# A change to a kernel

A Trainium2 kernel in Tile. Each change is traced through the code before it is run; then its result is given, and at the end why.

## The inputs

The reference program's inputs, by name, type and shape:

~~~text
L0_attn_x: float32 [4, 512, 128]
L0_attn_W_dq: float32 [64, 128]
L0_attn_W_uq: float32 [128, 64]
L0_attn_W_dkv: float32 [64, 128]
L0_attn_W_uk: float32 [128, 64]
L0_attn_W_uv: float32 [128, 64]
L0_attn_W_o: float32 [128, 128]
L0_ffn_router_w: float32 [128, 8]
L0_ffn_w0_kernel: float32 [8, 128, 688]
L0_ffn_w1_kernel: float32 [8, 128, 688]
L0_ffn_wo_kernel: float32 [8, 688, 128]
L1_attn_Wq: float32 [128, 128]
L1_attn_Wk: float32 [128, 128]
L1_attn_Wv: float32 [128, 128]
L1_attn_Wo: float32 [128, 128]
L1_attn_bo: float32 [128]
L1_ffn_Wr1: float32 [128, 32]
L1_ffn_br1: float32 [32]
L1_ffn_Wr2: float32 [32, 8]
L1_ffn_br2: float32 [8]
L1_ffn_Ws1: float32 [128, 512]
L1_ffn_bs1: float32 [512]
L1_ffn_Ws2: float32 [512, 128]
L1_ffn_bs2: float32 [128]
L1_ffn_We1: float32 [8, 128, 512]
L1_ffn_be1: float32 [8, 512]
L1_ffn_We2: float32 [8, 512, 128]
L1_ffn_be2: float32 [8, 128]
~~~

## The kernel

This version passes the check below. Parts that the changes do not touch are left out, as marked.

~~~python
import math
from types import SimpleNamespace
from contextlib import ExitStack
import concourse.bass as bass
import concourse.tile as tile
from concourse import mybir
from concourse.masks import make_identity
from concourse._compat import with_exitstack
F32 = mybir.dt.float32
F32R = mybir.dt.float32r
BF16 = mybir.dt.bfloat16
U32 = mybir.dt.uint32
I32 = mybir.dt.int32
AF = mybir.ActivationFunctionType
ALU = mybir.AluOpType
AX = mybir.AxisListType
P = 128
B, T, C = 4, 512, 128
NQ = T // P
NH, HD = 16, 8
NBLK = 4
SCALE = 1.0 / math.sqrt(HD)
EPS = 1e-5
NE = 8
BIG = 1e30
MASKED = -(2.0**100)
WHOLE = 1.5 * 2.0**23
NG = 4
CAP = 64
SLOTS = NG * CAP
H = 688
NHC = 6
TAIL = H - 5 * P
LAG = 2
I = 512
NIC = I // P
LOW = C // 4
NT = 2 * NQ
NBK = 2 * NT + NE - 1
ORDER = "mmmmmmmaaaaaaaaaa"
HT = 5
def bc(ap, axis, shape):
    return ap.unsqueeze(axis).to_broadcast(shape)
def merge(*streams):
    live = []
    for n, (gen, marks) in enumerate(streams):
        live.append([marks[0][0], n, 0, gen, marks])
    while live:
        it = min(live, key=lambda x: x[:2])
        _, n, k, gen, marks = it
        try:
            next(gen)
        except StopIteration:
            live.remove(it)
            continue
        k += 1
        if k == marks[-1][1] and len(marks[-1]) > 2:
            live.remove(it)
            continue
        for (t0, k0, *_), (t1, k1, *_) in zip(marks, marks[1:]):
            if k <= k1 or (t1, k1) == marks[-1][0:2]:
                it[0] = t0 + (t1 - t0) * (k - k0) / (k1 - k0)
                break
        it[2] = k
@with_exitstack
def macaron_kernel(
    ctx: ExitStack,
    tc: tile.TileContext,
    x_in,
# ... lines 70 to 97 left out
):
    nc = tc.nc
    const = ctx.enter_context(tc.tile_pool(name="const", bufs=1))
    ln = ctx.enter_context(tc.tile_pool(name="ln", bufs=2))
    dram = ctx.enter_context(tc.tile_pool(name="dram", bufs=1, space=bass.MemoryType.DRAM))
    pl = SimpleNamespace()
    def open_pool(stack, name, side="left", psum=False, bufs=1):
        with tc.using_default_side(side):
            kw = {"space": bass.MemoryType.PSUM} if psum else {}
            pool = stack.enter_context(tc.tile_pool(name=name, bufs=bufs, reuse_waits="tile", **kw))
        setattr(pl, name, pool)
    def big_tile(name):
        return pl.big.tile([P, 2, 512], F32, tag="big", name=name)
    def acc_tile(name):
        return pl.acc.tile([P, 512], F32, tag="acc", name=name)
    def raw(ap):
        return ap.bitcast(F32)
# ... lines 115 to 117 left out
    for b in range(B):
        xb = const.tile([P, NQ, C], F32, tag=f"x{b}", name=f"x{b}")
        nc.sync.dma_start(out=xb, in_=x_v[b])
        xs.append(xb)
    rw = const.tile([P, NE], F32, tag="rw", name="rw")
    nc.scalar.dma_start(out=rw, in_=router_w)
    ident = const.tile([P, P], F32, tag="ident", name="ident")
    make_identity(nc, ident)
    ident_h = const.tile([P, P], BF16, tag="ident_h", name="ident_h")
    nc.vector.tensor_copy(ident_h, ident)
    ones_h = const.tile([P, P], BF16, tag="ones_h", name="ones_h")
    nc.vector.memset(ones_h, 1.0)
    upper_h = const.tile([P, P], BF16, tag="upper_h", name="upper_h")
    neg_h = const.tile([P, P], BF16, tag="neg_h", name="neg_h")
    with tc.tile_pool(name="masks", bufs=1) as mp:
        m = mp.tile([P, P], F32, tag="m", name="m_upper")
        nc.gpsimd.memset(m, 1.0)
        nc.gpsimd.affine_select(
            out=m, in_=m, pattern=[[1, P]], compare_op=ALU.is_gt, fill=0.0, base=0, channel_multiplier=-1
        )
        nc.vector.tensor_copy(upper_h, m)
        m = mp.tile([P, P], F32, tag="m2", name="m_neg")
        nc.gpsimd.memset(m, 0.0)
        nc.gpsimd.affine_select(
            out=m, in_=m, pattern=[[-1, P]], compare_op=ALU.is_ge, fill=MASKED, base=0, channel_multiplier=1
        )
        nc.vector.tensor_copy(neg_h, m)
    iota_c = const.tile([P, CAP], F32, tag="iota_c", name="iota_c")
    nc.gpsimd.iota(
        iota_c, pattern=[[1, CAP]], base=0, channel_multiplier=0, allow_small_or_imprecise_dtypes=True
    )
    iota_m = const.tile([P, NE], F32, tag="iota_m", name="iota_m")
    nc.gpsimd.iota(
        iota_m, pattern=[[1, NE]], base=-NE, channel_multiplier=0, allow_small_or_imprecise_dtypes=True
    )
    base_r = const.tile([P, 2 * NG, NE], F32, tag="base_r", name="base_r")
# ... lines 154 to 160 left out
    mhalf = const.tile([P, NQ], F32, tag="mhalf", name="mhalf")
    nc.gpsimd.memset(mhalf, -0.5)
    def load(ap, rows, cols, name):
        t = const.tile([rows, cols], F32, tag=name, name=name)
        nc.scalar.dma_start(out=t, in_=ap)
        return t
    wr1 = load(Wr1, C, LOW, "wr1")
    br1_t = load(br1.rearrange("(p o) -> p o", o=1), LOW, 1, "br1")
    wr2 = const.tile([LOW + 1, NE], F32, tag="wr2", name="wr2")
    nc.scalar.dma_start(out=wr2[0:LOW, :], in_=Wr2)
    nc.scalar.dma_start(out=wr2[LOW : LOW + 1, :], in_=br2.rearrange("(o e) -> o e", o=1))
    b1 = const.tile([P, NE + 1, NIC], F32, tag="b1", name="b1")
    wqk0 = [const.tile([P, 2, C], F32R, tag=f"wqk0_{k}", name=f"wqk0_{k}") for k in range(2)]
    wv0 = const.tile([P, C], F32, tag="wv0", name="wv0")
    wqkv1 = const.tile([P, 3, C], F32, tag="wqkv1", name="wqkv1")
    wo1 = const.tile([P, C], F32, tag="wo1", name="wo1")
    def layernorm(b, name, pool=None):
        st = ln.tile([P, NQ, 6], F32, tag="st", name=f"st_{name}")
        mv = ln.tile([P, NQ, 2], F32, tag="mv", name=f"mv_{name}")
        for t in range(NQ):
            nc.vector.bn_stats(st[:, t, :], xs[b][:, t, :])
            nc.vector.bn_aggr(mv[:, t, :], st[:, t, :])
        var = ln.tile([P, NQ], F32, tag="var", name=f"var_{name}")
        nc.vector.tensor_scalar(var, mv[:, :, 1], EPS, None, ALU.add)
        rstd = ln.tile([P, NQ], F32, tag="rstd", name=f"rstd_{name}")
        nc.gpsimd.tensor_tensor(rstd, var, mhalf, ALU.pow)
        xn = (pool or ln).tile([P, NQ, C], F32, tag="xn", name=f"xn_{name}")
        for t in range(NQ):
            nc.vector.tensor_scalar(
                xn[:, t, :], xs[b][:, t, :], mv[:, t, 0:1], rstd[:, t : t + 1], ALU.subtract, ALU.mult
            )
        return xn
    def transpose_batch(src, name, ps=None):
        ps = acc_tile(f"pst_{name}") if ps is None else ps
        for t in range(NQ):
            nc.tensor.transpose(ps[:, t * P : (t + 1) * P], src[:, t, :], ident)
        return ps
    def split(dst_hi, dst_lo, src, hi_engine="act", lo_engine="dve"):
        if hi_engine == "act":
            nc.scalar.copy(dst_hi, src)
        else:
            nc.vector.tensor_copy(dst_hi, src)
        eng = nc.vector if lo_engine == "dve" else nc.gpsimd
        eng.tensor_tensor(dst_lo, src, raw(dst_hi), ALU.subtract)
    def product3(ps, w_hi, w_lo, x_hi, x_lo, start=True, stop=True):
        nc.tensor.matmul(ps, lhsT=w_hi, rhs=x_hi, start=start, stop=False)
        nc.tensor.matmul(ps, lhsT=w_hi, rhs=x_lo, start=False, stop=False)
        nc.tensor.matmul(ps, lhsT=w_lo, rhs=x_hi, start=False, stop=stop)
    def top2(lg, n, m1, m2, pool, name, again):
        shape = [P, n, NE]
        places = bc(iota_m, 1, shape)
        def tmp(tag, last=NE):
            return pool.tile([P, n, last], F32, tag=tag, name=f"{tag}_{name}")
# ... lines 214 to 240 left out
    def halves(h):
        return (2 * h, 2 * h + 1)
    def layer0():
        def wide(name, dt=F32R):
            return pl.u8.tile([P, 4 * T], dt, tag="u8", name=name)
        def row(name, dt=F32):
            return pl.u2.tile([P, T], dt, tag="u2", name=name)
        def arow(name, dt=F32):
            return pl.ua.tile([P, T], dt, tag="ua", name=name)
        def load_w(e, name):
            r = pl.wr.tile([P, 11 * P], F32, tag="wr", name=f"wr_{name}_{e}")
            tail = r[:, 10 * P : 11 * P].rearrange("p (u c) -> p u c", u=2)
            nc.gpsimd.memset(tail[:, :, TAIL:64], 0.0)
            for u, w in enumerate((w0_kernel, w1_kernel)):
                nc.sync.dma_start(out=r[:, 5 * u * P : 5 * (u + 1) * P], in_=w[e][:, 0 : 5 * P])
                nc.sync.dma_start(out=tail[:, u, 0:TAIL], in_=w[e][:, 5 * P : H])
            w = pl.ws.tile([P, 2, 11, P], F32R, tag="ws", name=f"ws_{name}_{e}")
            dst = w.rearrange("p s k c -> p s (k c)")
            split(dst[:, 0, :], dst[:, 1, :], r)
            return w
        zero = const.tile([P, NH], F32, tag="zero", name="zero")
        nc.vector.memset(zero, 0.0)
        def small_weights():
            def loaded(ap, rows, cols, name):
                t = row(name)[0:rows, 0:cols]
                nc.scalar.dma_start(out=t, in_=ap)
                return t
            def transposed(t, rows, cols, name):
                ps = acc_tile(f"ps_{name}")
                nc.tensor.transpose(ps[0:cols, 0:rows], t, ident[0:rows, 0:rows])
                return ps[0:cols, 0:rows]
            def product(lhsT, rhs, m, n, name, keep=True):
                ps = acc_tile(f"ps_{name}")
                nc.tensor.matmul(ps[0:m, 0:n], lhsT=lhsT, rhs=rhs, start=True, stop=True)
                return kept(ps[0:m, 0:n], m, n, name) if keep else ps[0:m, 0:n]
            def kept(ps, m, n, name):
                t = row(name)[0:m, 0:n]
                nc.vector.tensor_copy(t, ps)
                return t
            R = 64
# ... lines 281 to 313 left out
        def f0_prep(r, h, st):
            name = f"f0_{r}{h}"
            n = 2 * NG
            lg = pl.rt.tile([P, 2, NG, NE], F32, tag="lg", name=f"lg_{name}")
# ... lines 318 to 339 left out
            m12 = pl.rt.tile([P, 2, NG, 2, NE], BF16, tag="m12", name=f"m12_{name}")
# ... lines 341 to 344 left out
            W = NG * 2 * NE
# ... lines 346 to 354 left out
            def tmp(tag):
                return pl.rt.tile([P, n, NE], F32, tag=tag, name=f"{tag}_{name}")
# ... lines 357 to 359 left out
            first_n = pl.rt.tile([P, NG, NE], F32, tag="first_n", name=f"first_n_{name}")
# ... lines 361 to 401 left out
            idx = pl.rt.tile([P, n, 2], U32, tag="idx", bufs=2, name=f"idx_{name}")
            gate = pl.rt.tile([P, n, 2], F32, tag="gate", bufs=2, name=f"gate_{name}")
            rowf = pl.rt.tile([P, n, 2], F32, tag="rowf", name=f"rowf_{name}")
# ... lines 405 to 413 left out
        def f0_main(r, h, st):
            name = f"f0_{r}{h}"
            eo_d = dram.tile([NE * SLOTS, C], F32, tag=f"eo{r}{h}", name=f"eo_{name}")
            st["eo"] = eo_d
            def hidden(e, m, w):
                x_hi, x_lo = (st["xe"][e // 4][:, s, e % 4, :] for s in range(2))
                hT = row(f"hT_{name}_{e}_{m}").rearrange("p (k c) -> p k c", k=2)
                ps = big_tile(f"ps_h_{name}_{e}_{m}").rearrange("p u (k c) -> p u k c", k=2)
                parts = [(u, k, 5 * u + 2 * m + k) for u in range(2) for k in range(2) if 2 * m + k < 5]
                if m == 2:
                    parts.append((0, 1, 10))
                for u, k, at in parts:
                    product3(ps[:, u, k, :], w[:, 0, at, :], w[:, 1, at, :], x_hi, x_lo)
                gl = row(f"gl_{name}_{e}_{m}").rearrange("p (k c) -> p k c", k=2)
                nc.scalar.activation(gl, ps[:, 0], AF.Gelu_apprx_tanh)
                if m < 2:
                    nc.vector.tensor_tensor(hT, gl, ps[:, 1], ALU.mult)
                else:
                    nc.vector.tensor_tensor(hT[:, 0, :], gl[:, 0, :], ps[:, 1, 0, :], ALU.mult)
                    nc.vector.tensor_tensor(
                        hT[0:TAIL, 1, :], gl[0:TAIL, 1, :], ps[64 : 64 + TAIL, 0, 1, :], ALU.mult
                    )
                return hT
            def load_wo(e):
                wo = pl.fw.tile([P, NHC, C], F32, tag="wo", name=f"wo_{name}_{e}")
                full = (NHC - 1) * P
                nc.sync.dma_start(
                    out=wo[:, 0 : NHC - 1, :], in_=wo_kernel[e, 0:full, :].rearrange("(k p) c -> p k c", p=P)
                )
                nc.sync.dma_start(out=wo[0:TAIL, NHC - 1, :], in_=wo_kernel[e, full:H, :])
                return wo
            def outputs(e, m, hT, wo, ps):
                for s in range(2):
                    for k in range(2 * m, 2 * m + 2):
                        K = P if k < NHC - 1 else TAIL
                        nc.tensor.matmul(
                            ps[:, s * C : (s + 1) * C],
                            lhsT=hT[0:K, k % 2, s * P : (s + 1) * P],
                            rhs=wo[0:K, k, :],
                            start=(s == 0 and k == 0),
                            stop=(s == 1 and k == NHC - 1),
                        )
                if m == 2:
                    eo = pl.fw.tile([P, 2, C], F32, tag="eo", name=f"eo_{name}_{e}")
                    nc.scalar.copy(eo.rearrange("p s c -> p (s c)"), ps[:, 0 : 2 * C])
                    nc.sync.dma_start(
                        out=eo_d[e * SLOTS : (e + 1) * SLOTS, :].rearrange("(s p) c -> p s c", p=P), in_=eo
                    )
            waiting = []
            ws_of = {}
            for e in range(NE):
# ... lines 465 to 468 left out
                for m in range(3):
# ... lines 470 to 472 left out
                    if m == 0 and e + 1 < NE:
                        ws_of[e + 1] = load_w(e + 1, name)
                    if len(waiting) > LAG:
                        outputs(*waiting.pop(0))
                    yield
            for it in waiting:
                outputs(*it)
                yield
        def f0_tail(r, h, st):
            name = f"f0_{r}{h}"
            for t in range(2 * NQ):
                i = (t % 2) * NG + t // 2
                y = pl.fw.tile([P, 2, C], F32, tag="y2", bufs=2, name=f"y2_{name}_{t}")
# ... lines 486 to 499 left out
        stacks = [
            [dram.tile([NH * 32, T], F32, tag=f"stack{k}{u}", name=f"stack{k}{u}") for u in range(2)]
            for k in range(2)
        ]
        for k in range(2):
# ... lines 505 to 507 left out
            else:
                one = const.tile([P, 1], F32, tag="row1", name="row1")
# ... lines 510 to 519 left out
        for k in range(2):
            va = pl.attc.tile([P, NQ, NH * 9 + 24], F32, tag=f"va{k}", name=f"va{k}")
# ... lines 522 to 524 left out
        mp = pl.attc.tile([P, NQ, 4, 32], F32R, tag="mpad", name="mpad")
# ... lines 526 to 558 left out
        def att_load(b, blk, st):
            both = []
            for k in range(2):
                t = arow(f"s{k}_{b}_{blk}", F32R)
                nc.gpsimd.dma_start(out=t, in_=stacks[k][b % 2][blk * P : (blk + 1) * P, :])
                both.append(t)
            st[blk] = both
        def quadrant(i):
            return slice(32 * i, 32 * i + 32)
        def maxima(b, blk, st):
            q, k = st[blk]
            name = f"m_{b}_{blk}"
            mneg = pl.att.tile([P, NQ, 4], F32, tag="mneg", name=f"mneg_{name}")
# ... lines 572 to 604 left out
        def attend(b, blk, st):
# ... lines 606 to 610 left out
            def scores(kcs, pair):
# ... lines 612 to 625 left out
                es = pl.att.tile([P, 2, T], F32, tag="es", bufs=4, name=f"es_{name}_{kcs[0]}_{pair}")
# ... lines 627 to 639 left out
            def values(kcs, es):
                for kc in kcs:
                    q0 = kc * P
                    for i in range(4):
                        at = 9 * (4 * blk + i)
                        nc.tensor.matmul(
                            po[quadrant(i), q0:T],
                            lhsT=va[:, kc, at : at + 32],
                            rhs=es[i // 2][:, i % 2, at_of[kc] : at_of[kc] + T - q0],
                            start=(kc == 0),
                            stop=(kc == NQ - 1),
                        )
# ... lines 652 to 669 left out
            rec = pl.att.tile([P, NQ, 4, 1], F32, tag="rec", name=f"rec_{name}")
            nc.vector.reciprocal(rec, pv[:, :, :, 0:1])
            y = pl.att.tile([P, NQ, 32], F32, tag="y", name=f"y_{name}")
# ... lines 673 to 709 left out
    def layer1():
        WB = I + NIC
        def bank(tag, name):
            pool, tag, bufs = psum_of[tag]
            return getattr(pl, pool).tile([P, 512], F32, tag=tag, bufs=bufs, name=name)
        def iota(shape, pattern, base, mult, tag):
            t = pl.p1.tile(shape, F32, tag=tag, name=tag)
            nc.gpsimd.iota(
                t, pattern=pattern, base=base, channel_multiplier=mult, allow_small_or_imprecise_dtypes=True
            )
            return t
# ... lines 721 to 724 left out
        tiles = iota([P, NT, 2], [[1, NT], [0, 2]], 0, 0, "tiles")
        which = iota([P, NT, 2], [[0, NT], [1, 2]], 1, 0, "which")
        spare_p = iota([P, NBK], [[P, NBK]], (NT - NBK) * P, 1, "spare_p")
        below = pl.p1.tile([P, NE, NE], F32, tag="below", name="below")
# ... lines 729 to 739 left out
        def l1_setup():
            w1_d = dram.tile([NE, P, WB], F32, tag="w1_d", name="w1_d")
# ... lines 742 to 745 left out
            w2 = pl.m1c.tile([P, NE + 1, NIC, C], F32, tag="w2", name="w2")
            wsh = pl.m1c.tile([P, 2, I], F32R, tag="wsh", name="wsh")
            wsr = pl.u2.tile([P, I], F32, tag="u2", name="wsr")
# ... lines 749 to 753 left out
            b2 = pl.m1c.tile([NE + 1, C], F32, tag="b2", name="b2")
            bsr = pl.m1c.tile([NE + 1, C], F32, tag="bsr", name="bsr")
# ... lines 756 to 760 left out
            b2p = pl.m1c.tile([3, NE + 1, C], BF16, tag="b2p", name="b2p")
            for k in range(3):
                bh = pl.m1c.tile([NE + 1, C], BF16, tag=f"bh{k}", name=f"bh{k}")
# ... lines 764 to 769 left out
        def f1_prep(n, h, st):
            name = f"f1_{n}{h}"
            lg = pl.p1.tile([P, NT, NE], F32, tag="lg", name=f"lg_{name}")
            xn_d = dram.tile([NT * P, C], F32, tag=f"xn{n}{h}", name=f"xn_{name}")
            st["xnT"] = []
            for i, b in enumerate(halves(h)):
# ... lines 776 to 781 left out
                xnT = pl.p1.tile([P, T], F32, tag="xnT", bufs=4, name=f"xnT_{name}_{i}")
# ... lines 783 to 786 left out
                rT = pl.p1.tile([LOW + 1, T], F32, tag="rT", name=f"rT_{name}_{i}")
                nc.gpsimd.memset(rT[LOW : LOW + 1, :], 1.0)
                nc.scalar.activation(rT[0:LOW, :], ps[0:LOW, :], AF.Relu, bias=br1_t)
                ps = bank("r", f"ps_r2_{name}_{i}")
# ... lines 791 to 802 left out
            m12 = pl.p1.tile([P, NT, 2, NE], BF16, tag="m12", name=f"m12_{name}")
            m1, m2 = m12[:, :, 0, :], m12[:, :, 1, :]
            prob = top2(lg, NT, m1, m2, pl.p1, name, again=False)
            yield
            W = NT * 2 * NE
# ... lines 808 to 824 left out
            total = pl.p1.tile([P, NE, 1], F32, tag="total", name=f"total_{name}")
# ... lines 826 to 828 left out
            sq = pl.p1.tile([P, NE, NE], F32, tag="sq", name=f"sq_{name}")
# ... lines 830 to 832 left out
            nblk = pl.p1.tile([P, NE], F32, tag="nblk", name=f"nblk_{name}")
            nc.vector.tensor_reduce(nblk.unsqueeze(2), sq, AX.X, ALU.add)
            nc.vector.tensor_tensor(sq, below, bc(nblk, 1, [P, NE, NE]), ALU.mult)
            ahead = pl.p1.tile([P, NE], F32, tag="ahead", name=f"ahead_{name}")
            nc.vector.tensor_reduce(ahead.unsqueeze(2), sq, AX.X, ALU.add)
            of = pl.p1.tile([1, NBK, NE], BF16, tag="of", name=f"of_{name}")
            nc.vector.tensor_tensor(
                of, bc(step_p[0:1, :], 2, [1, NBK, NE]), bc(ahead[0:1, :], 1, [1, NBK, NE]), ALU.is_ge
            )
            be = pl.p1.tile([1, NBK, 1], F32, tag="be", name=f"be_{name}")
            nc.vector.tensor_reduce(be, of, AX.X, ALU.add)
            bei = pl.p1.tile([1, NBK], I32, tag="bei", bufs=2, name=f"bei_{name}")
            nc.vector.tensor_scalar(bei.unsqueeze(2), be, 1.0, None, ALU.subtract)
            st["be"] = bei
            yield
            pos = pl.p1.tile([P, NT * 2, NE], F32, tag="pos", name=f"pos_{name}")
# ... lines 849 to 855 left out
            rowf = pl.p1.tile([P, NT * 2, 1], F32, tag="rowf", name=f"rowf_{name}")
            nc.vector.tensor_reduce(rowf, pos, AX.X, ALU.add)
            blk = pl.p1.tile([P, NT * 2, 1], F32, tag="blk", name=f"blk_{name}")
            nc.vector.tensor_scalar(blk, rowf, 0.5 - P / 2, 1.0 / P, ALU.add, ALU.mult)
            nc.vector.tensor_scalar(blk, blk, WHOLE, None, ALU.add)
            nc.vector.tensor_scalar(blk, blk, WHOLE, None, ALU.subtract)
            place = pl.p1.tile([P, NT * 2, 1], F32, tag="place", name=f"place_{name}")
            nc.vector.scalar_tensor_tensor(place, blk, -float(P), rowf, ALU.mult, ALU.add)
            yield
            shape = [P, NT * 2, NBK]
            a = pl.p1.tile(shape, BF16, tag="a", name=f"a_{name}")
            nc.vector.tensor_tensor(a, blk.to_broadcast(shape), bc(iota_b, 1, shape), ALU.is_equal)
            a2 = pl.p1.tile([P, NT * 2, 3, NBK], BF16, tag="a2", name=f"a2_{name}")
            nc.vector.tensor_scalar(a2[:, :, 0, :], a, part, None, ALU.mult)
            for u, what in enumerate((tiles, which)):
                nc.vector.tensor_tensor(
                    a2[:, :, 1 + u, :], a, what.rearrange("p t s -> p (t s)").unsqueeze(2).to_broadcast(shape), ALU.mult
                )
            r = pl.p1.tile([P, NT * 2, P], BF16, tag="r", name=f"r_{name}")
            shape = [P, NT, P]
            for k in range(2):
                nc.vector.tensor_tensor(
                    r[:, k * NT : (k + 1) * NT, :],
                    bc(iota_p, 1, shape),
                    place[:, k * NT : (k + 1) * NT, :].to_broadcast(shape),
                    ALU.is_equal,
                )
                yield
            pt = bank("r", f"pt_{name}")
            for g in range(NT * 2):
                nc.tensor.matmul(
                    pt[:, 0 : 3 * NBK],
                    lhsT=r[:, g, :],
                    rhs=a2[:, g].rearrange("p u b -> p (u b)"),
# ... lines 890 to 892 left out
            tokf = pl.p1.tile([P, 3, NBK], F32, tag="tokf", name=f"tokf_{name}")
            nc.vector.tensor_copy(tokf, pt[:, 0 : 3 * NBK].rearrange("p (u b) -> p u b", u=3))
            toki = pl.p1.tile([P, NBK], U32, tag="toki", bufs=2, name=f"toki_{name}")
            nc.vector.scalar_tensor_tensor(toki, tokf[:, 1, :], float(P), tokf[:, 0, :], ALU.mult, ALU.add)
            to = pl.p1.tile([P, NBK], U32, tag="to", bufs=2, name=f"to_{name}")
            spare, which_f = (pl.p1.tile([P, NBK], F32, tag=f"to{k}", name=f"to{k}_{name}") for k in range(2))
            nc.vector.scalar_tensor_tensor(spare, tokf[:, 2, :], 0.0, spare_p, ALU.is_equal, ALU.mult)
            nc.vector.scalar_tensor_tensor(which_f, tokf[:, 2, :], float(NT * P), toki, ALU.mult, ALU.add)
            nc.vector.scalar_tensor_tensor(to, which_f, float((NBK - NT) * P), spare, ALU.add, ALU.add)
            st["to"] = to
            st["tok"] = toki
            st["xn"] = xn_d
            yield
            shape = [P, NT, NE]
            d = pl.p1.tile(shape, F32, tag="d", name=f"d_{name}")
            nc.vector.tensor_tensor(d, m2, m1, ALU.subtract)
            nc.vector.tensor_tensor(d, d, prob, ALU.mult)
            gate = pl.p1.tile([P, NT, 2], F32, tag="gate", bufs=2, name=f"gate_{name}")
            g1, g2 = gate[:, :, 0:1], gate[:, :, 1:2]
            nc.vector.tensor_reduce(g2, d, AX.X, ALU.add)
            nc.scalar.activation(g2, g2, AF.Exp, scale=0.5)
            nc.vector.tensor_scalar(g1, g2, 1.0, None, ALU.add)
            nc.vector.reciprocal(g1, g1)
            nc.vector.tensor_tensor(g2, g2, g1, ALU.mult)
            nc.vector.tensor_scalar(gate, gate, 0.5, None, ALU.mult)
            st["gate"] = gate
            yield
        def f1_shared(n, b, xnT):
            x2 = [pl.m1.tile([P, T], F32R, tag=f"x2{s}", bufs=1, name=f"x2{s}_{n}_{b}") for s in range(2)]
            split(*x2, xnT)
            hT = []
            for k in range(NIC):
# ... lines 925 to 927 left out
                hT.append(pl.m1.tile([P, T], F32, tag="hT", bufs=HT, name=f"hTs_{n}_{b}_{k}"))
# ... lines 929 to 945 left out
        def f1_main(n, h, st):
            name = f"f1_{n}{h}"
            y_d = dram.tile([(NBK + 2 * NT) * P, C], F32, tag=f"y{n}{h}", name=f"y_{name}")
            st["y"] = y_d
            FOUR = 4
            def gather(q):
                xe = pl.m1.tile([P, FOUR, C], F32, tag="xe", name=f"xe_{name}_{q}")
                m = min(FOUR, NBK - q * FOUR)
                for j in range(m):
                    k = q * FOUR + j
                    nc.gpsimd.indirect_dma_start(
                        out=xe[:, j, :],
                        out_offset=None,
                        in_=st["xn"],
                        in_offset=bass.IndirectOffsetOnAxis(ap=st["tok"][:, k : k + 1], axis=0),
                    )
                ps = bank("x", f"ps_xe_{name}_{q}")
                for j in range(m):
                    nc.tensor.transpose(ps[:, j * P : (j + 1) * P], xe[:, j, :], ident)
                xeT = pl.m1.tile([P, FOUR, P], F32, tag="xeT", name=f"xeT_{name}_{q}")
                nc.scalar.copy(
                    xeT[:, 0:m, :], ps[:, 0 : m * P].rearrange("p (j c) -> p j c", c=P)
                )
                return xeT
            def hidden(k, xeT):
                ps = bank("h", f"ps_h_{name}_{k}")
                wb = pl.m1.tile([P, WB], F32, tag="wb", bufs=4, name=f"wb_{name}_{k}")
                e = nc.sync.value_load(st["be"][0:1, k : k + 1], min_val=0, max_val=NE - 1)
                nc.sync.dma_start(out=wb, in_=w.w1_d[bass.ds(e, 1)].rearrange("a p c -> (a p) c"))
                for c in range(NIC):
                    nc.tensor.matmul(
                        ps[:, c * P : (c + 1) * P],
                        lhsT=wb[:, c * P : (c + 1) * P],
                        rhs=xeT[:, k % FOUR, :],
                        start=True,
                        stop=True,
                    )
                hT = pl.m1.tile([P, T], F32, tag="hT", bufs=HT, name=f"hT_{name}_{k}").rearrange(
                    "p (c s) -> p c s", c=NIC
                )
                for c in range(NIC):
                    nc.scalar.activation(
                        hT[:, c, :], ps[:, c * P : (c + 1) * P], AF.Silu, bias=wb[:, I + c : I + c + 1]
                    )
                return hT
            def outputs(k, hT):
                q, j = divmod(k, FOUR)
                m = min(FOUR, NBK - q * FOUR)
                if j == 0:
                    st["po"] = bank("y", f"ps_y_{name}_{q}")
                ps = st["po"]
                e = nc.tensor.value_load(st["be"][0:1, k : k + 1], min_val=0, max_val=NE - 1)
                for c in range(NIC):
                    nc.tensor.matmul(
                        ps[:, j * C : (j + 1) * C],
                        lhsT=hT[:, c, :],
                        rhs=w.w2[:, bass.ds(e, 1), c, :].rearrange("p a c -> p (a c)"),
                        start=(c == 0),
                        stop=False,
                    )
                nc.tensor.matmul(
                    ps[:, j * C : (j + 1) * C],
                    lhsT=ones_h[0:3, :],
                    rhs=w.b2p[:, bass.ds(e, 1), :].rearrange("p a c -> p (a c)"),
                    start=False,
                    stop=True,
                )
                if j == m - 1:
                    y = pl.m1.tile([P, FOUR, C], F32, tag="y", name=f"y_{name}_{q}")
                    nc.scalar.copy(y[:, 0:m, :], ps[:, 0 : m * C].rearrange("p (j c) -> p j c", c=C))
                    for i in range(m):
                        put = nc.gpsimd.indirect_dma_start(
                            out=y_d,
                            out_offset=bass.IndirectOffsetOnAxis(ap=st["to"][:, k - j + i : k - j + i + 1], axis=0),
                            in_=y[:, i, :],
                            in_offset=None,
                        )
                        tc.declare_no_dep(put.ins, group=f"y_{name}", reason="rows of their own")
                        tc.add_to_no_dep_group(f"y_{name}", put.ins)
            waiting = []
            xeT = gather(0)
            for k in range(NBK):
                if k % FOUR == 0:
                    now = xeT
                    if k + FOUR < NBK:
                        xeT = gather(k // FOUR + 1)
                waiting.append((k, hidden(k, now)))
                if len(waiting) > LAG:
                    outputs(*waiting.pop(0))
                yield
            for it in waiting:
                outputs(*it)
            yield
        def f1_tail(n, b, st):
            y = pl.m1.tile([P, 2, NQ, C], F32, tag="y2", bufs=2, name=f"y2_{n}{b}")
            y_v = st["y"][NBK * P :, :].rearrange("(s t p) c -> s p t c", s=2, p=P)
            for s in range(2):
                nc.sync.dma_start(out=y[:, s], in_=y_v[s][:, NQ * (b % 2) : NQ * (b % 2) + NQ, :])
            for t in range(NQ):
                xt = xs[b][:, t, :]
                for s in range(2):
                    nc.vector.scalar_tensor_tensor(
                        xt, y[:, s, t, :], st["gate"][:, NQ * (b % 2) + t, s : s + 1], xt, ALU.mult, ALU.add
                    )
                yield
            if n == 1:
                nc.sync.dma_start(out=out_v[b], in_=xs[b])
        NR = T // 16
        diags = SimpleNamespace()
        def att_consts():
            diags.k = pl.a1.tile([P, NR, 16 * NH], F32, tag="kd", name="kd")
            diags.q = pl.a1.tile([P, 2, NR // 2, 2 * NH], F32, tag="qd", name="qd")
            diags.v = pl.a1.tile([P, 8 * HD, 2 * NR], F32, tag="vd", name="vd")
            nc.gpsimd.memset(diags.q, 0.0)
            nc.gpsimd.memset(diags.k, 0.0)
            nc.gpsimd.memset(diags.v, 0.0)
        def attention(b):
            xn = layernorm(b, f"a1_{b}", pl.a1)
            ps = bank("a", f"pst_a1_{b}")
            for t in range(NQ):
                nc.tensor.transpose(ps[:, t * P : (t + 1) * P], xn[:, t, :], ident)
            xnT = pl.a1.tile([P, T], F32, tag="xnTa", name=f"xnT_a1_{b}")
            nc.scalar.copy(xnT, ps)
            yield
            q_d, k_d = (dram.tile([T, C], F32, tag=f"{k}{b}", name=f"{k}_d{b}") for k in "qk")
            v_d = dram.tile([C, T], F32, tag=f"v{b}", name=f"v_d{b}")
            qk = pl.a1.tile([P, 2, NQ, C], F32, tag="qk", name=f"qk_{b}")
            for m in range(2):
                ps = bank("a", f"ps_qk_{b}_{m}")
                for t in range(2):
                    at = (2 * m + t) * P
                    nc.tensor.matmul(
                        ps[:, t * 2 * C : (t + 1) * 2 * C],
                        lhsT=xnT[:, at : at + P],
                        rhs=wqkv1[:, 0:2, :].rearrange("p k c -> p (k c)"),
                        start=True,
# ... lines 1082 to 1084 left out
            for k, d in enumerate((q_d, k_d)):
                nc.sync.dma_start(out=d.rearrange("(t p) c -> p t c", p=P), in_=qk[:, k])
            ps = bank("a", f"ps_v1_{b}")
            nc.tensor.matmul(ps, lhsT=wqkv1[:, 2, :], rhs=xnT, start=True, stop=True)
            vT = pl.a1.tile([P, T], F32, tag="vT", name=f"vT_{b}")
            nc.scalar.copy(
                vT.rearrange("p (c r m) -> p c r m", r=NR, m=2), ps.rearrange("p (r m c) -> p c r m", r=NR, m=2)
            )
            nc.sync.dma_start(out=v_d, in_=vT)
            yield
            for c in range(16):
                nc.sync.dma_start(
                    out=diags.k[8 * c : 8 * c + 8, :, NH * c : NH * (c + 1)],
                    in_=k_d.rearrange("(r c) (d h) -> c d r h", c=16, d=HD)[c],
                )
            for u in range(2):
                nc.sync.dma_start(
                    out=diags.q[:, u, :, NH * u : NH * (u + 1)],
                    in_=q_d.rearrange("(u r c) (d h) -> u c d r h", u=2, c=16, d=HD)[u].rearrange(
                        "c d r h -> (c d) r h"
                    ),
                )
            yield
            es = []
            for m in range(2):
                ps = bank("a", f"ps_s1_{b}_{m}")
                for j in range(2):
                    for u in range(2):
                        for i in range(4):
                            r = 4 * (2 * m + j) + i
                            nc.tensor.matmul(
                                ps[32 * i : 32 * i + 32, j * 256 : (j + 1) * 256],
                                lhsT=diags.q[:, u, r, :],
                                rhs=diags.k[:, u * NR // 2 + r, :],
                                start=(u == 0),
                                stop=(u == 1),
                            )
                shape = [P, T // NH, NH]
                mx = pl.a1.tile([P, T // NH, 1], F32, tag="mx1", bufs=2, name=f"mx1_{b}_{m}")
                psn = ps.rearrange("p (g k) -> p g k", k=NH)
                nc.vector.tensor_reduce(mx, psn, AX.X, ALU.max)
                e = pl.a1.tile(shape, F32, tag="e", bufs=3, name=f"e_{b}_{m}")
                nc.vector.tensor_tensor(e, psn, mx.to_broadcast(shape), ALU.subtract)
                nc.scalar.activation(e, e, AF.Exp, scale=SCALE)
                sm = pl.a1.tile([P, T // NH, 1], F32, tag="sm1", bufs=2, name=f"sm1_{b}_{m}")
                nc.vector.tensor_reduce(sm, e, AX.X, ALU.add)
                nc.vector.reciprocal(sm, sm)
                nc.vector.tensor_tensor(e, e, sm.to_broadcast(shape), ALU.mult)
                es.append(e.rearrange("p g k -> p (g k)"))
                yield
            for c in range(8):
                nc.sync.dma_start(
                    out=diags.v[NH * c : NH * (c + 1), HD * c : HD * (c + 1), :],
                    in_=v_d.rearrange("(h d) (c x) -> c h d x", d=HD, c=8)[c],
                )
            yT = pl.a1.tile([P, T], F32, tag="yT", name=f"yT_{b}")
            for m, e in enumerate(es):
                ps = bank("a", f"ps_eT_{b}_{m}")
                for i in range(4):
                    nc.tensor.transpose(ps[:, i * P : (i + 1) * P], e[:, i * P : (i + 1) * P], ident)
                eT = pl.a1.tile([P, T], F32, tag="eT", bufs=2, name=f"eT_{b}_{m}")
                nc.scalar.copy(eT, ps)
                ps = bank("a", f"ps_o1_{b}_{m}")
                pso = ps.rearrange("p (j u m x) -> p j m u x", j=2, u=2, m=2)
                vd = diags.v.rearrange("p x (u r m) -> p m r u x", u=2, m=2)
                for j in range(2):
                    for half in range(2):
                        for i in range(4):
                            at = (2 * j + half) * P + 32 * i
                            nc.tensor.matmul(
                                pso[32 * i : 32 * i + 32, j, half],
                                lhsT=eT[:, at : at + 32],
                                rhs=vd[:, half, 4 * (2 * m + j) + i],
                                start=True,
                                stop=True,
                            )
                o = pl.a1.tile([P, T], F32, tag="o", bufs=2, name=f"o_{b}_{m}")
                nc.scalar.copy(o, ps)
                yield
                ps = bank("a", f"ps_oT_{b}_{m}")
                for i in range(4):
                    nc.tensor.transpose(ps[:, i * P : (i + 1) * P], o[:, i * P : (i + 1) * P], ident)
                to = yT.rearrange("p (h u j i) -> p u j i h", u=2, j=4, i=4)
                of = ps.rearrange("p (j w i u h) -> p w u j i h", j=2, w=2, i=4, u=2)
                for u in range(2):
# ... lines 1170 to 1172 left out
            for t in range(NQ):
                at = slice(t * C, (t + 1) * C)
                nc.tensor.matmul(ps[:, at], lhsT=yT[:, at], rhs=wo1, start=True, stop=False)
                nc.tensor.matmul(ps[:, at], lhsT=ones_h[0:3, :], rhs=w.b2p[:, NE, :], start=False, stop=True)
            nc.vector.tensor_tensor(xs[b], xs[b], ps.rearrange("p (t c) -> p t c", c=C), ALU.add)
            yield
        return SimpleNamespace(
            prep=f1_prep,
            main=f1_main,
            shared=f1_shared,
            tail=f1_tail,
            attention=attention,
            att_consts=att_consts,
            setup=l1_setup,
        )
    def span(gen, *marks):
        return gen, marks
    def run(*gens):
        for g in gens:
            for _ in g:
                pass
    right = ExitStack()
    open_pool(right, "p1", side="right")
    open_pool(right, "m1c", side="right")
    ps_left, ps_right = ExitStack(), ExitStack()
    open_pool(ps_left, "big", psum=True, bufs=3)
    open_pool(ps_right, "acc", side="right", psum=True, bufs=2)
    psum_of["r"] = "acc", "acc", 2
    ffn0, att0 = ExitStack(), ExitStack()
    for name, bufs in (("wr", 1), ("ws", 2), ("fw", 2), ("rt", 1), ("u8", 4), ("u2", 11)):
        open_pool(ffn0, name, bufs=bufs)
    for name, bufs in (("ua", 9), ("att", 2), ("attc", 1)):
        open_pool(att0, name, bufs=bufs)
    l0 = layer0()
    fst = {(r, h): {} for r in range(4) for h in range(2)}
    def prep(r, h):
        yield from (l0.prep if r < 2 else l1.prep)(r % 2, h, fst[r, h])
    def main(r, h):
        yield from (l0.main if r < 2 else l1.main)(r % 2, h, fst[r, h])
    def tail(r, h):
        yield from l0.tail(r, h, fst[r, h])
    def tail1(n, b):
        yield from l1.tail(n, b, fst[2 + n, b // 2])
    def shared(n, b):
        yield from l1.shared(n, b, fst[2 + n, b // 2]["xnT"][b % 2])
    run(prep(0, 0))
    l1 = layer1()
    def attention(h):
        first, second = (l1.attention(b) for b in halves(h))
        for gen, steps in ((first, 3), (second, 2), (first, 2), (second, 1), (first, None), (second, None)):
            while steps is None or steps > 0:
                if next(gen, 0) == 0:
                    break
                steps = None if steps is None else steps - 1
                yield
    merge(
        span(main(0, 0), (0, 0), (56, 26)),
        span(prep(0, 1), (4, 0), (40, 12)),
        span(l0.small_weights(), (6, 0), (30, 8)),
        span(main(0, 1), (56, 0), (90, 14), (165, 26)),
        span(tail(0, 0), (56.5, 0), (64, 4)),
        span(l0.att_prep(0, l0.ast[0]), (65, 0), (78, 5)),
        span(l0.att_prep(1, l0.ast[1]), (80, 0), (100, 5)),
        span(l0.att_main((0, 1)), (85, 0), (165, 140)),
        span(l1.setup(), (100, 0), (101, 1)),
        span(tail(0, 1), (166, 0), (174, 4)),
        span(prep(1, 0), (168, 0), (185, 12)),
        span(l0.att_prep(2, l0.ast[2]), (180, 0), (190, 5)),
        span(l0.att_prep(3, l0.ast[3]), (195, 0), (220, 5)),
        span(main(1, 0), (185, 0), (245, 26)),
        span(l0.att_main((2, 3)), (200, 0), (280, 140)),
        span(tail(1, 0), (246, 0), (250, 4)),
        span(prep(2, 0), (251, 0), (268, 10)),
    )
    att0.close()
# ... lines 1248 to 1250 left out
    psum_of.update(h=("hy", "h", 1), y=("hy", "y", 1), x=("acc", "acc", 2))
    open_pool(right, "m1", side="right")
    l1a0 = main(2, 0)
    merge(
        span(prep(1, 1), (0, 0), (20, 12)),
        span(l1a0, (0, 0), (25, 12, "pause")),
        span(main(1, 1), (22, 0), (75, 26)),
        span(tail(1, 1), (77, 0), (85, 4)),
    )
    ffn0.close()
    ps_left.close()
    open_pool(ps_left, "late", psum=True)
    psum_of.update(h=("late", "h", 2), y=("late", "y", 2), a=("hy", "h", 1), x=("hy", "y", 1))
    att1 = ExitStack()
    open_pool(att1, "a1")
    l1.att_consts()
    run(l1a0, shared(0, 0), shared(0, 1))
    run(prep(2, 1), tail1(0, 0), tail1(0, 1), attention(0))
    run(shared(0, 2), shared(0, 3), main(2, 1), tail1(0, 2), tail1(0, 3), prep(3, 0), attention(1))
    run(prep(3, 1), shared(1, 0), shared(1, 1), main(3, 0), tail1(1, 0), tail1(1, 1))
    run(main(3, 1), shared(1, 2), shared(1, 3), tail1(1, 2), tail1(1, 3))
    for stack in (att1, right, ps_left, ps_right):
        stack.close()
_INS = [
# ... lines 1275 to 1280 left out
_OUTS = [((B, T, C), "float32")]
def kernel(**inputs):
    import numpy as _np
    import concourse.bacc as _bacc
    import concourse.tile as _tile
    from concourse import mybir as _mybir
    from concourse.bass_utils import run_bass_kernel_spmd as _run
    nc = _bacc.Bacc("TRN2", target_bir_lowering=False, num_devices=1)
    arrays, args = {}, []
    for name in _INS:
        a = _np.ascontiguousarray(inputs[name])
        arrays[f"in_{name}_dram"] = a
        args.append(nc.dram_tensor(f"in_{name}_dram", a.shape, _mybir.dt.from_np(a.dtype), kind="ExternalInput").ap())
    for i, (shape, dtype) in enumerate(_OUTS):
        dt = _mybir.dt.from_np(_np.dtype(dtype))
        args.append(nc.dram_tensor(f"out_{i}_dram", shape, dt, kind="ExternalOutput").ap())
    with _tile.TileContext(nc, schedule_with_timeline_sim=True) as tc:
        macaron_kernel(tc, *args)
    r = _run(nc, [arrays], core_ids=[0])
    got = tuple(r.results[0][f"out_{i}_dram"] for i in range(len(_OUTS)))
    return got[0]
~~~

## The check

Each version is built for the chip and then run in the instruction-level simulator with its race detector on. The run must end, and the outputs must be finite and agree with the reference within bounds. A version can fail by a data race, a semaphore race, a deadlock, NaN or inf, wrong values, a read of memory that it has not written, or a refusal by the build. The simulator fills memory that was never written with NaN and refuses most reads of bytes that still belong to an earlier tile. Tile gives a tile its slot at its first write; tiles of one tag take their slots in the order in which the code first writes them, while other ready work may be reordered; a deadlock over slots is found when the kernel is built.

## Change 1, to the kernel above

~~~diff
--- before.py
+++ after.py
@@ -1,6 +1,6 @@
 import math
 from types import SimpleNamespace
-from contextlib import ExitStack
+from contextlib import ExitStack, nullcontext
 import concourse.bass as bass
 import concourse.tile as tile
 from concourse import mybir
@@ -39,6 +39,7 @@
 NBK = 2 * NT + NE - 1
 ORDER = "mmmmmmmaaaaaaaaaa"
 HT = 5
+NWB = 4
 def bc(ap, axis, shape):
     return ap.unsqueeze(axis).to_broadcast(shape)
 def merge(*streams):
@@ -883,7 +884,7 @@
                 yield
             pt = bank("r", f"pt_{name}")
             for g in range(NT * 2):
-                nc.tensor.matmul(
+                st["routed"] = nc.tensor.matmul(
                     pt[:, 0 : 3 * NBK],
                     lhsT=r[:, g, :],
                     rhs=a2[:, g].rearrange("p u b -> p (u b)"),
@@ -967,11 +968,15 @@
                     xeT[:, 0:m, :], ps[:, 0 : m * P].rearrange("p (j c) -> p j c", c=P)
                 )
                 return xeT
+            wbs = {}
+            def load_w(k):
+                if k < NBK:
+                    wbs[k] = pl.m1.tile([P, WB], F32, tag="wb", bufs=NWB, name=f"wb_{name}_{k}")
+                    e = nc.sync.value_load(st["be"][0:1, k : k + 1], min_val=0, max_val=NE - 1)
+                    nc.sync.dma_start(out=wbs[k], in_=w.w1_d[bass.ds(e, 1)].rearrange("a p c -> (a p) c"))
             def hidden(k, xeT):
                 ps = bank("h", f"ps_h_{name}_{k}")
-                wb = pl.m1.tile([P, WB], F32, tag="wb", bufs=4, name=f"wb_{name}_{k}")
-                e = nc.sync.value_load(st["be"][0:1, k : k + 1], min_val=0, max_val=NE - 1)
-                nc.sync.dma_start(out=wb, in_=w.w1_d[bass.ds(e, 1)].rearrange("a p c -> (a p) c"))
+                wb = wbs.pop(k)
                 for c in range(NIC):
                     nc.tensor.matmul(
                         ps[:, c * P : (c + 1) * P],
@@ -987,6 +992,7 @@
                     nc.scalar.activation(
                         hT[:, c, :], ps[:, c * P : (c + 1) * P], AF.Silu, bias=wb[:, I + c : I + c + 1]
                     )
+                load_w(k + NWB)
                 return hT
             def outputs(k, hT):
                 q, j = divmod(k, FOUR)
@@ -1023,7 +1029,10 @@
                         tc.declare_no_dep(put.ins, group=f"y_{name}", reason="rows of their own")
                         tc.add_to_no_dep_group(f"y_{name}", put.ins)
             waiting = []
+            for k in range(NWB):
+                load_w(k)
             xeT = gather(0)
+            yield
             for k in range(NBK):
                 if k % FOUR == 0:
                     now = xeT
@@ -1037,7 +1046,7 @@
                 outputs(*it)
             yield
         def f1_tail(n, b, st):
-            y = pl.m1.tile([P, 2, NQ, C], F32, tag="y2", bufs=2, name=f"y2_{n}{b}")
+            y = pl.m1.tile([P, 2, NQ, C], F32, tag="y2", name=f"y2_{n}{b}")
             y_v = st["y"][NBK * P :, :].rearrange("(s t p) c -> s p t c", s=2, p=P)
             for s in range(2):
                 nc.sync.dma_start(out=y[:, s], in_=y_v[s][:, NQ * (b % 2) : NQ * (b % 2) + NQ, :])
@@ -1053,12 +1062,13 @@
         NR = T // 16
         diags = SimpleNamespace()
         def att_consts():
-            diags.k = pl.a1.tile([P, NR, 16 * NH], F32, tag="kd", name="kd")
-            diags.q = pl.a1.tile([P, 2, NR // 2, 2 * NH], F32, tag="qd", name="qd")
+            diags.k = [pl.a1.tile([P, NR, 16 * NH], F32, tag=f"kd{u}", name=f"kd{u}") for u in range(2)]
+            diags.q = [pl.a1.tile([P, 2, NR // 2, 2 * NH], F32, tag=f"qd{u}", name=f"qd{u}") for u in range(2)]
             diags.v = pl.a1.tile([P, 8 * HD, 2 * NR], F32, tag="vd", name="vd")
-            nc.gpsimd.memset(diags.q, 0.0)
-            nc.gpsimd.memset(diags.k, 0.0)
-            nc.gpsimd.memset(diags.v, 0.0)
+            for d in (diags.k[0], diags.q[0], diags.v, diags.k[1], diags.q[1]):
+                flat = d.rearrange("p a b c -> p (a b c)") if len(d.shape) == 4 else d.rearrange("p a b -> p (a b)")
+                for at in range(0, flat.shape[1], 1024):
+                    nc.vector.memset(flat[:, at : at + 1024], 0.0)
         def attention(b):
             xn = layernorm(b, f"a1_{b}", pl.a1)
             ps = bank("a", f"pst_a1_{b}")
@@ -1086,7 +1096,7 @@
                 nc.sync.dma_start(out=d.rearrange("(t p) c -> p t c", p=P), in_=qk[:, k])
             ps = bank("a", f"ps_v1_{b}")
             nc.tensor.matmul(ps, lhsT=wqkv1[:, 2, :], rhs=xnT, start=True, stop=True)
-            vT = pl.a1.tile([P, T], F32, tag="vT", name=f"vT_{b}")
+            vT = pl.a1.tile([P, T], F32, tag="o", name=f"vT_{b}")
             nc.scalar.copy(
                 vT.rearrange("p (c r m) -> p c r m", r=NR, m=2), ps.rearrange("p (r m c) -> p c r m", r=NR, m=2)
             )
@@ -1094,15 +1104,21 @@
             yield
             for c in range(16):
                 nc.sync.dma_start(
-                    out=diags.k[8 * c : 8 * c + 8, :, NH * c : NH * (c + 1)],
+                    out=diags.k[b % 2][8 * c : 8 * c + 8, :, NH * c : NH * (c + 1)],
                     in_=k_d.rearrange("(r c) (d h) -> c d r h", c=16, d=HD)[c],
                 )
             for u in range(2):
                 nc.sync.dma_start(
-                    out=diags.q[:, u, :, NH * u : NH * (u + 1)],
+                    out=diags.q[b % 2][:, u, :, NH * u : NH * (u + 1)],
                     in_=q_d.rearrange("(u r c) (d h) -> u c d r h", u=2, c=16, d=HD)[u].rearrange(
                         "c d r h -> (c d) r h"
                     ),
+                )
+            yield
+            for c in range(8):
+                nc.sync.dma_start(
+                    out=diags.v[NH * c : NH * (c + 1), HD * c : HD * (c + 1), :],
+                    in_=v_d.rearrange("(h d) (c x) -> c h d x", d=HD, c=8)[c],
                 )
             yield
             es = []
@@ -1114,8 +1130,8 @@
                             r = 4 * (2 * m + j) + i
                             nc.tensor.matmul(
                                 ps[32 * i : 32 * i + 32, j * 256 : (j + 1) * 256],
-                                lhsT=diags.q[:, u, r, :],
-                                rhs=diags.k[:, u * NR // 2 + r, :],
+                                lhsT=diags.q[b % 2][:, u, r, :],
+                                rhs=diags.k[b % 2][:, u * NR // 2 + r, :],
                                 start=(u == 0),
                                 stop=(u == 1),
                             )
@@ -1123,7 +1139,7 @@
                 mx = pl.a1.tile([P, T // NH, 1], F32, tag="mx1", bufs=2, name=f"mx1_{b}_{m}")
                 psn = ps.rearrange("p (g k) -> p g k", k=NH)
                 nc.vector.tensor_reduce(mx, psn, AX.X, ALU.max)
-                e = pl.a1.tile(shape, F32, tag="e", bufs=3, name=f"e_{b}_{m}")
+                e = pl.a1.tile(shape, F32, tag="e", bufs=2, name=f"e_{b}_{m}")
                 nc.vector.tensor_tensor(e, psn, mx.to_broadcast(shape), ALU.subtract)
                 nc.scalar.activation(e, e, AF.Exp, scale=SCALE)
                 sm = pl.a1.tile([P, T // NH, 1], F32, tag="sm1", bufs=2, name=f"sm1_{b}_{m}")
@@ -1132,12 +1148,7 @@
                 nc.vector.tensor_tensor(e, e, sm.to_broadcast(shape), ALU.mult)
                 es.append(e.rearrange("p g k -> p (g k)"))
                 yield
-            for c in range(8):
-                nc.sync.dma_start(
-                    out=diags.v[NH * c : NH * (c + 1), HD * c : HD * (c + 1), :],
-                    in_=v_d.rearrange("(h d) (c x) -> c h d x", d=HD, c=8)[c],
-                )
-            yT = pl.a1.tile([P, T], F32, tag="yT", name=f"yT_{b}")
+            yT = pl.a1.tile([P, T], F32, tag="xnTa", name=f"yT_{b}")
             for m, e in enumerate(es):
                 ps = bank("a", f"ps_eT_{b}_{m}")
                 for i in range(4):
@@ -1158,7 +1169,7 @@
                                 start=True,
                                 stop=True,
                             )
-                o = pl.a1.tile([P, T], F32, tag="o", bufs=2, name=f"o_{b}_{m}")
+                o = pl.a1.tile([P, T], F32, tag="o", name=f"o_{b}_{m}")
                 nc.scalar.copy(o, ps)
                 yield
                 ps = bank("a", f"ps_oT_{b}_{m}")
@@ -1217,12 +1228,13 @@
         yield from l1.shared(n, b, fst[2 + n, b // 2]["xnT"][b % 2])
     run(prep(0, 0))
     l1 = layer1()
-    def attention(h):
+    def attention(h, st):
         first, second = (l1.attention(b) for b in halves(h))
-        for gen, steps in ((first, 3), (second, 2), (first, 2), (second, 1), (first, None), (second, None)):
+        for gen, steps in ((first, 4), (second, 3), (first, None), (second, None)):
             while steps is None or steps > 0:
-                if next(gen, 0) == 0:
-                    break
+                with tc.issue_after(st["routed"].ins) if steps is None else nullcontext():
+                    if next(gen, 0) == 0:
+                        break
                 steps = None if steps is None else steps - 1
                 yield
     merge(
@@ -1253,7 +1265,7 @@
     l1a0 = main(2, 0)
     merge(
         span(prep(1, 1), (0, 0), (20, 12)),
-        span(l1a0, (0, 0), (25, 12, "pause")),
+        span(l1a0, (0, 0), (25, 13, "pause")),
         span(main(1, 1), (22, 0), (75, 26)),
         span(tail(1, 1), (77, 0), (85, 4)),
     )
@@ -1263,12 +1275,21 @@
     psum_of.update(h=("late", "h", 2), y=("late", "y", 2), a=("hy", "h", 1), x=("hy", "y", 1))
     att1 = ExitStack()
     open_pool(att1, "a1")
+    run(l1a0, shared(0, 0), shared(0, 1))
+    run(prep(2, 1))
+    l1b0 = main(2, 1)
+    next(l1b0)
+    run(tail1(0, 0), tail1(0, 1))
     l1.att_consts()
-    run(l1a0, shared(0, 0), shared(0, 1))
-    run(prep(2, 1), tail1(0, 0), tail1(0, 1), attention(0))
-    run(shared(0, 2), shared(0, 3), main(2, 1), tail1(0, 2), tail1(0, 3), prep(3, 0), attention(1))
-    run(prep(3, 1), shared(1, 0), shared(1, 1), main(3, 0), tail1(1, 0), tail1(1, 1))
-    run(main(3, 1), shared(1, 2), shared(1, 3), tail1(1, 2), tail1(1, 3))
+    run(attention(0, fst[2, 1]))
+    run(shared(0, 2), shared(0, 3), l1b0, tail1(0, 2), tail1(0, 3), prep(3, 0))
+    l1a1 = main(3, 0)
+    next(l1a1)
+    run(attention(1, fst[3, 0]))
+    run(prep(3, 1))
+    l1b1 = main(3, 1)
+    run(shared(1, 0), shared(1, 1), l1a1, tail1(1, 0), tail1(1, 1))
+    run(shared(1, 2), shared(1, 3), l1b1, tail1(1, 2), tail1(1, 3))
     for stack in (att1, right, ps_left, ps_right):
         stack.close()
 _INS = [
~~~

### Trace

1. Hunks in order.
 - The import of `nullcontext`, and the constant `NWB = 4`.
 - `st["routed"]` keeps the last routing matmul of `f1_prep`.
 - `load_w(k)` takes over the `wb` tile, its `value_load` and its DMA. `hidden` pops it and then calls `load_w(k + NWB)`.
 - `f1_main` preloads four weights, gathers, and yields once more.
 - Tag `y2` in `m1` goes from 2 slots to 1.
 - `diags.k` and `diags.q` become pairs, and the memsets move from gpsimd to vector in runs of 1024.
 - `vT` takes tag `o` (1 slot), `yT` takes tag `xnTa` (1 slot), `e` goes from 3 slots to 2.
 - The `diags.v` load moves ahead of the scores, with one more yield.
 - `attention(h, st)` has new step counts and `tc.issue_after`.
 - The pause mark goes from 12 to 13. The final runs are reordered, with early `next(l1b0)` and `next(l1a1)`.

2. Weight ring. `NBK` = 2*8+8-1 = 23. The preamble makes `wb` 0..3 in four slots. At k=0, `wbs.pop(0)` feeds four matmuls and four bias reads, and then `load_w(4)` takes the slot that those reads free. At k=11 tile 11 is popped and 15 is loaded. At k=18 tile 22 is loaded; at k=19 `if k < NBK` is false for 23. k=22 pops the last tile. Is any tile popped before it is loaded? No: tile k is loaded either in the preamble or at k-4. The new DMA is traced after all reads of the old tile, so the slot wait points backwards only.

3. Register and data for the load. `e = nc.sync.value_load(st["be"][0:1, k : k + 1], ...)` is on the queue that issues the DMA and is used in the next line. `st["be"]` is set in `f1_prep`, and each main is first advanced after its prep: `prep(2, 0)` ends in the first merge (its marks have no pause), `prep(2, 1)` ends before `next(l1b0)`, `prep(3, 0)` before `next(l1a1)`, and `prep(3, 1)` before `l1b1` runs. `w.w1_d` comes from setup in the first merge, as before.

4. Pause. Before, twelve yields meant that k=0..11 were done. Now the preamble takes one and k=0..11 take twelve, and `(25, 13, "pause")` stops at the same place. Tiles 12..15 are in flight in `m1`, which stays open past `ffn0.close()`. The half-filled `st["po"]` of q=2 is in pool `hy`, exactly as before, and `gather(4)` at k=12 takes `hy`/`y` after outputs 10 and 11, which need only already computed `hT`. The retargeting of banks sees the same state.

5. Early gather of `main(2, 1)`. `gather(0)` writes `xe`, bank `x` = `("hy","y",1)`, and `xeT`. The bank is copied out within the call, so nothing in it is held over the attention. Only `xeT` and four `wb` tiles are held, and attention uses neither tag. Is either tag wanted by code run in between? `tail1` uses `y2` and `shared` uses `x2` and `hT` as far as printed (part of `f1_shared` is left out). `prep(3, 1)`, run between `next(l1a1)` and the rest of `l1a1`, uses `p1` and bank `r`. No cycle appears.

6. Two-slot results of prep. `bei`, `toki`, `to` and `gate` have two slots. `prep(3, 0)` reuses those of (2,0), whose main and `tail1(0, 0..1)` come earlier. `prep(3, 1)` reuses those of (2,1), whose `l1b0` and `tail1(0, 2..3)` come earlier. The four `xnT` slots go the same way: `shared(0, 2)` and `shared(0, 3)` precede `prep(3, 1)`.

7. Order of the data in `xs`. `tail1(0, 0)`, `tail1(0, 1)`, `attention(0)`, `prep(3, 0)` keep that order. `tail1(0, 2..3)`, `attention(1)`, `prep(3, 1)` do too. The early `next` calls only read `xn_d`, which prep wrote. `y2` with one slot: four reads per s precede the next tail's DMA, so it costs only overlap.

8. Yields in `attention(b)`: 1 after xnT, 2 after v_d, 3 after k and q, 4 after v, 5 and 6 after each `es`, 7 and 8 after each `o`, then the end. The first batch takes 4 steps, so kd0, qd0 and vd are loaded. The second takes 3, so kd1 and qd1 are loaded, but not vd. The first runs to the end and reads vd; then the second writes vd at its step 4. Could the second overwrite vd too early? Its write is traced after the first's matmuls and Tile orders it behind those reads. Copies `diags.k[b % 2]` alternate, and the DMA and the matmul use the same index.

9. Tag `xnTa`, one slot: xnT of b=0, xnT of b=1, yT of b=0, yT of b=1. The last printed reader of the second xnT is `ps_v1`, before yield 2, so yT of b=0 can take the slot. Tag `o`: vT0, vT1, o_0, o_1, then those of b=1. vT1 is read by its DMA to `v_d` before yield 2, and each `o` by the four transposes after its yield, before the next `o`. Sizes agree: all are `[P, T]` F32. Tag `e`: e0 and e1 of the first are both consumed before the second's e0, because the first finishes alone. The old interleaving needed the third slot; the new one does not.

10. Memsets. `diags.k[u]` has 3 dims and flattens to 32*256 = 8192, eight runs. `diags.q[u]` has 4 dims and flattens to 1024, one run. `diags.v` is 64*64 = 4096, four runs. All bytes are zeroed before the diagonal DMAs, so no NaN stands off the diagonal. VectorE may write fp32 SBUF. `att_consts()` is now later, but still before `attention(0)`, its first user.

11. `issue_after`. The edges go from attention's TensorE instructions back to the routing matmul of `fst[2, 1]` or `fst[3, 0]`. Both preps have been run by then, and `for g in range(NT * 2)` always sets the key. Does that matmul wait on anything in the attention it precedes? `prep(2, 1)` handles batches 2 and 3, and `prep(3, 0)` needs only `attention(0)`. All its slots free through earlier code. The edge is backward and adds no cycle.

12. Space per partition, printed tiles only, in the last phase.
 - const: about 15392.
 - ln: 2*2240 = 4480.
 - p1: about 21248, of which xnT 8192, r 4096, a2 2208, rT 2048.
 - m1c: 18432+4096+512+512+2304+768 = 26624.
 - m1: x2 4096, hT 10240, xe 2048, xeT 2048, wb 4*2080 = 8320, y 2048, y2 4096, together 32896.
 - a1: kd 65536, qd 8192, vd 16384, xn 2048, xnTa 2048, qk 4096, o 2048, mx1 and sm1 512, e 4096, eT 4096, together 109056.

 The sum is 209696. The Trainium skill (SBUF — State Buffer) gives about 208 KiB usable, which leaves about 3,100 B. The left-out lines hold at least `iota_b`, `iota_p`, `step_p` and the temporaries of `top2`. The visible uses suggest small tiles of 32 to 512 B, so a fit is likely but cannot be shown in full. Growth over the passing version is 36864 - 12288 = 24576. The earlier ffn0 phase shrinks by the 4096 of `y2`.

13. PSUM. No pool changes: `hy`, `late` (2+2) and `acc` (2) remain. Attention's single bank `a` is read out before each next tile in every printed place. With the two batches less interleaved, no tile of one batch is held in the bank while the other starts.

14. Weighing. No race, stale read or slot cycle follows from the printed lines. The riskiest new access is yT in the slot of the second xnT, closed by `ps_v1` being that tile's last printed reader before yield 2. The remaining doubt is the SBUF total of step 12, which would show as a refusal by the build. The forecast is a pass.

Verdict before the run: it passes the check (chance of passing: 80 in 100).

### Result

The version passed the check.

## Why change 1 passed

A near version deadlocked:

~~~text
DeadlockException: Deadlock detected!
Tile x20_1_3_11299 (needed by I-11301, InstTensorCopy from kernel.py::201) is waiting for a slot of tag 'x20' of pool 'm1' (bufs=1); all of that tag's slots are held by x20_1_2_11253.
Tile wb_f1_10_4_10315 (needed by I-10325, InstDMACopy from kernel.py::976) is waiting for a slot of tag 'wb' of pool 'm1' (bufs=4); all of that tag's slots are held by wb_f1_11_0_10129, wb_f1_11_1_10140, wb_f1_11_2_10151, wb_f1_11_3_10162.
Tile xeT_f1_10_1_10303 (needed by I-10304, InstTensorCopy from kernel.py::967) is waiting for a slot of tag 'xeT' of pool 'm1' (bufs=1); all of that tag's slots are held by xeT_f1_11_0_10191.
[cut]
~~~

From that version to this one:

~~~diff
--- before.py
+++ after.py
@@ -1289,5 +1289,4 @@
     run(prep(3, 1))
     l1b1 = main(3, 1)
-    next(l1b1)
     run(shared(1, 0), shared(1, 1), l1a1, tail1(1, 0), tail1(1, 1))
     run(shared(1, 2), shared(1, 3), l1b1, tail1(1, 2), tail1(1, 3))
~~~

The place most likely to break is the early `next` on a main. It runs the preamble and takes all four `wb` slots (`NWB = 4`) and the single `xeT` slot. This is safe only if no earlier main still has tiles of those tags to write, because slots of one tag are handed out in the order in which the code first writes them. In the passing version `next(l1b0)` follows `run(l1a0, ...)`, and `next(l1a1)` follows the run that finishes `l1b0`. `l1b1 = main(3, 1)` only creates a generator, which does nothing until `l1a1` is finished.

The near version adds `next(l1b1)` before `l1a1` is resumed. The message shows `wb_f1_11_0` to `wb_f1_11_3` holding every `wb` slot while `wb_f1_10_4` waits, and `xeT_f1_11_0` holding the slot that `xeT_f1_10_1` needs. The `x20` wait is likely a consequence. The first-write rule is the stated rule for Tile, and the message bears it out. The build found the cycle, so nothing reached a chip.

The trace in hindsight. The forecast was right, and steps 2 and 5 carry it. Step 5 tested held tiles against attention and `prep(3, 1)`, but never against another main, which is where the near version fails. Step 9 is false in "The old interleaving needed the third slot": the old counts 3, 2, 2, 1, None, None also trace the first batch to its end before the second's first `e`. Step 8 is false in "7 and 8 after each `o`, then the end": each pass also yields after its copies into `yT`, so the yields after each `o` are 7 and 9, and an eleventh yield follows the update of `xs[b]`. Step 7 is false in "only read `xn_d`": the preamble also reads `st["be"]`, `st["tok"]` and `w.w1_d`. The pass settles the space doubt of step 12, which, like parts of steps 5 and 13, rested on left-out lines.

To carry over. When a change starts a generator early so that it prefetches into a ring, check that every earlier user of the same tags has already written its last tile. Count the slots that the preamble takes against the tiles which the other generator still has to write.
